# A change to a kernel

A Trainium2 kernel in raw Bass. Each change is traced through the code before it is run; then its result is given, and at the end why.

## The inputs

From the reference program:

~~~python
kernel_name = 'mk_gnn_preln_d1_gnn_r8_a14c38'
_drawn_inputs = setup_inputs
def setup_inputs(seed: int=0):
    np.random.seed(seed)
    _w = jnp.asarray
    def _rec_inputs():
        import jax
        import jax.numpy as jnp
        _gk = jax.random.key(seed)
        x = -0.000202 + 1 * jax.random.normal(jax.random.fold_in(_gk, 1), (6250, 128), jnp.float32)
        _s = jax.random.randint(jax.random.fold_in(_gk, 2), (50000,), 0, 6250, jnp.int32)
        _d = jax.random.randint(jax.random.fold_in(_gk, 3), (50000,), 0, 6250, jnp.int32)
        _loop = jnp.arange(6250, dtype=jnp.int32)
        src = jnp.concatenate([_s, _d, _loop])
        dst = jnp.concatenate([_d, _s, _loop])
        _o = jnp.argsort(dst, stable=True)
        src = src[_o]
        dst = dst[_o]
        edge_attr_128 = -8.16379e-05 + 0.999858 * jax.random.normal(jax.random.fold_in(_gk, 12), (106250, 128), jnp.float32)
        return (x, src, dst, edge_attr_128)
    x, src, dst, edge_attr_128 = _rec_inputs()
    def _L0_gnn_setup():
        import jax, jax.numpy as jnp
        import numpy as np
        N_NODES = 6250
        N_EDGES = 100000
        F_X = 128
        F_E = 128
        HIDDEN = 512
        F_OUT = 128
        key = jax.random.key(seed)
        k1, k2, k3, k4, k5, k6 = jax.random.split(key, 6)
        nodes = jax.random.normal(k1, (N_NODES, F_X), dtype=jnp.float32)
        edge_attr = jax.random.normal(k2, (N_EDGES, F_E), dtype=jnp.float32)
        senders = jax.random.randint(k3, (N_EDGES,), 0, N_NODES, dtype=jnp.int32)
        receivers = jax.random.randint(k4, (N_EDGES,), 0, N_NODES, dtype=jnp.int32)
        W1 = jax.random.normal(k5, (F_E + F_X, HIDDEN), dtype=jnp.float32) * (1.0 / np.sqrt(F_E + F_X))
        b1 = jnp.zeros((HIDDEN,), dtype=jnp.float32)
        W2 = jax.random.normal(k6, (HIDDEN, F_OUT), dtype=jnp.float32) * (1.0 / np.sqrt(HIDDEN))
        b2 = jnp.zeros((F_OUT,), dtype=jnp.float32)
        return {'nodes': nodes, 'edge_attr': edge_attr, 'senders': senders, 'receivers': receivers, 'W1': W1, 'b1': b1, 'W2': W2, 'b2': b2}
    _L0_gnn_all = _L0_gnn_setup()
    _L0_gnn_in = {k: v for k, v in _L0_gnn_all.items() if k in ('W1', 'b1', 'W2', 'b2')}
    del _L0_gnn_all
    return {'x': x, 'src': src, 'dst': dst, 'edge_attr_128': edge_attr_128, 'L0_gnn_W1': _L0_gnn_in['W1'], 'L0_gnn_b1': _L0_gnn_in['b1'], 'L0_gnn_W2': _L0_gnn_in['W2'], 'L0_gnn_b2': _L0_gnn_in['b2']}
def setup_inputs(seed=0):
    import zlib
    import numpy as np
    out = dict(_drawn_inputs(seed))
    spreads = {'L0_gnn_b1': (0.0, 0.1), 'L0_gnn_b2': (0.0, 0.1)}
    factors = {}
    for name, (base, spread) in spreads.items():
        noise = np.random.default_rng([zlib.crc32(name.encode()), seed]).standard_normal(out[name].shape)
        drawn = base * np.exp(spread * noise) if base else spread * noise
        out[name] = jnp.asarray(drawn.astype(out[name].dtype))
    for name, factor in factors.items():
        out[name] = (out[name] * factor).astype(out[name].dtype)
    return out
~~~

## The kernel

This version passes the check below. Parts that the changes do not touch are left out, as marked.

~~~python
from contextlib import ExitStack
import concourse.bass as bass
from concourse import mybir
P = 128
F32 = mybir.dt.float32
F32R = mybir.dt.float32r
I32 = mybir.dt.int32
ALU = mybir.AluOpType
ACT = mybir.ActivationFunctionType
AX_X = mybir.AxisListType.X
G = 3
CHUNK = P * G
W = 32
TILES = 4
ROUND = TILES * CHUNK
RING = 8
HOTS = 8
BLOCK = 2 * P
SLACK = 3 * CHUNK
WIDE = 512
CLEARS = 8
def graph_layer(nc, x, dst, edge_attr, W1, b1, W2, b2, out):
    N, F = x.shape
    E = edge_attr.shape[0]
    H = W1.shape[1]
    HT = H // P
    MEAN = E // N
    FULL = E // CHUNK
    REST = E - FULL * CHUNK
    GR = 7
    KREST = REST // GR
    NR = FULL // TILES
    NROUNDS = NR + 1
    NB = -(-N // BLOCK)
    NLAST = N - (NB - 1) * BLOCK
    NWIDE = -(-(N + W) // WIDE)
    CC = FULL - 2 * P
# ... lines 38 to 45 left out
    for b in range(NB - 1):
        assert ROUND * rounds_by(b) - SLACK >= MEAN * BLOCK * (b + 1) or rounds_by(b) == NROUNDS
    ROUNDS = [list(range(rounds_by(b - 1) if b else 0, rounds_by(b))) for b in range(NB)]
    assert max(len(r) for r in ROUNDS) <= 4
    def chunks_of(r):
        return [FULL] if r == NR else list(range(r * TILES, (r + 1) * TILES))
    def chunks_by(b):
# ... lines 53 to 69 stand in the diff
            return ctx.enter_context(nc.sbuf_tensor(name, shape, dt))
        def sem(name):
            return ctx.enter_context(nc.semaphore(name))
        edges = sb("edges", [P, RING, TILES * G * F])
        aggT = sb("aggT", [P, NWIDE * WIDE])
        hT_hi = sb("hT_hi", [P, N], F32R)
        hT_lo = sb("hT_lo", [P, N], F32R)
        xs = sb("xs", [P, NB, 2 * F])
        onehot = sb("onehot", [P, HOTS, TILES * G, W])
        relA = sb("relA", [P, CHUNK])
        relB = sb("relB", [P, CHUNK])
# ... lines 81 to 84 left out
        colA = sb("colA", [P, 8])
        colB = sb("colB", [P, 8])
        colC = sb("colC", [CC, 8])
        colD = sb("colD", [1, 8])
        limit = sb("limit", [P, 3])
        base_tab = sb("base_tab", [1, NROUNDS * TILES], I32)
# ... lines 91 to 93 left out
        ident = sb("ident", [P, P])
        sums = sb("sums", [P, 2, 4 * F])
        w1 = sb("w1", [P, 2, H])
# ... lines 97 to 100 left out
        w2 = sb("w2", [P, HT, F])
        b1_row = sb("b1_row", [HT, P])
        b1_col = sb("b1_col", [P, HT])
# ... lines 104 to 113 left out
        outrow = sb("outrow", [P, 2, 2 * F])
        early = hidden[:, :, :].rearrange("p t n -> p (t n)").bitcast(I32)
        dstA = early[:, 0:CHUNK]
        dstB = early[:, CHUNK:2 * CHUNK]
        dstC = early[0:CC, 2 * CHUNK:3 * CHUNK]
        dstD = early[0:1, 3 * CHUNK:3 * CHUNK + REST]
# ... lines 120 to 124 left out
        bank = [ctx.enter_context(nc.psum_tensor(f"bank{i}", [P, 512], F32)) for i in range(8)]
# ... lines 126 to 128 left out
        hid_ps = [bank[3], bank[4], bank[6], bank[7]]
        out_ps = bank[5]
        row_ps = bank[5]
# ... lines 132 to 137 stand in the diff
        b2_landed = sem("b2_landed")
        w1_landed = sem("w1_landed")
        w2_landed = sem("w2_landed")
        edges_landed = [sem(f"edges_landed{i}") for i in range(RING)]
# ... lines 142 to 146 left out
        agg_cleared = sem("agg_cleared")
        rel_ready = sem("rel_ready")
        rel_turned = sem("rel_turned")
        rel_copied = sem("rel_copied")
        bases_turned = sem("bases_turned")
        bases_ready = sem("bases_ready")
        overrun_ready = sem("overrun_ready")
        overrun_turned = sem("overrun_turned")
# ... lines 155 to 167 left out
        b1_ready = sem("b1_ready")
# ... lines 169 to 175 left out
        hidden_summed = sem("hidden_summed")
        hidden_ready = sem("hidden_ready")
        out_summed = sem("out_summed")
        out_added = sem("out_added")
        over_read = sem("over_read")
        stored = sem("stored")
        vec_step = sem("vec_step")
        wide_rel_ready = sem("wide_rel_ready")
        wide_turned = sem("wide_turned")
        wide_copied = sem("wide_copied")
# ... lines 186 to 190 left out
        rounds_v = edge_attr[0:FULL * CHUNK, :].rearrange("(r t p g) f -> p r t (g f)", p=P, g=G, t=TILES)
        chunks_v = edge_attr[0:FULL * CHUNK, :].rearrange("(c p g) f -> p c (g f)", p=P, g=G)
        rest_v = edge_attr[FULL * CHUNK:E, :].rearrange("(p g) f -> p (g f)", g=GR)
        x_v = x[0:(NB - 1) * BLOCK, :].rearrange("(b p j) f -> p b (j f)", p=P, j=2)
        x_last_v = x[(NB - 1) * BLOCK:N, :].rearrange("(p j) f -> p (j f)", j=2)
        out_v = out[0:(NB - 1) * BLOCK, :].rearrange("(b p j) f -> p b (j f)", p=P, j=2)
# ... lines 197 to 199 left out
        def _(sp):
            def load(r):
                if r >= RING:
                    sp.wait_ge(round_summed, r - RING + 1)
                slot = r % RING
                if r == NR:
                    sp.dma_start(edges[0:KREST, slot, 0:GR * F], rest_v).then_inc(edges_landed[slot], 16)
                else:
                    sp.dma_start(edges[:, slot, :].rearrange("p (t n) -> p t n", t=TILES),
                                 rounds_v[:, r, :, :]).then_inc(edges_landed[slot], 16)
            def load_x(b):
                if b - 3 >= 4:
                    sp.wait_ge(x_landed[b % 4], 16 * ((b - 3) // 4))
                sp.dma_start(xs[:, b, :], x_v[:, b, :]).then_inc(x_landed[b % 4], 16)
            def store(n, s):
                sp.wait_ge(out_added, n + 1)
                bs = blocks_of(s)
# ... lines 217 to 241 stand in the diff
            sp.wait_ge(flag_ready, 1)
            again = sp.value_load(flag[0:1, 0:1], min_val=0, max_val=1)
            with sp.If(again > 0):
                with sp.Fori(0, FULL) as c:
                    sp.wait_ge(wide_summed, c * NWIDE + 1)
# ... lines 247 to 254 stand in the diff
        @block.gpsimd
        def _(pool):
            def spread(b):
                w, par = width(b), b % 2
                pool.wait_ge(stats_ready, b + 1)
                if b >= 2:
                    pool.wait_ge(xn_ready, b - 1)
                nc.gpsimd.tensor_scalar(var[0:w, par, :], meanvar[0:w, par, :, 1], 1e-5, None,
                                        ALU.add).then_inc(var_ready, 1)
# ... lines 264 to 270 left out
            nc.gpsimd.memset(ident[:, :], 0.0).then_inc(const_step, 1)
            nc.gpsimd.iota(iota_i[:, 0:WIDE], [[1, WIDE]], base=0, channel_multiplier=0).then_inc(iota_i_ready, 1)
            for i in range(3):
                nc.gpsimd.iota(limit_i[:, i:i + 1], [[0, 1]], base=i * P * CHUNK - SLACK,
                               channel_multiplier=CHUNK).then_inc(const_step, 1)
            nc.gpsimd.memset(power[:, :], -0.5).then_inc(const_step, 1)
            pool.wait_ge(const_step, 5)
            nc.gpsimd.affine_select(out=ident[:, :], in_=ident[:, :], compare_op=ALU.not_equal, fill=1.0,
# ... lines 279 to 298 stand in the diff
                if b >= 2:
                    act.wait_ge(h_turned, b - 1)
                for j in range(2):
                    ins = nc.scalar.activation(xn[0:w, par, j, :], xs[0:w, b, j * F:(j + 1) * F], ACT.Relu,
                                               bias=shift[0:w, par, j:j + 1], scale=rstd[0:w, par, j:j + 1])
                ins.then_inc(xn_ready, 1)
            def h_out(b):
                w = width(b)
                act.wait_ge(h_turned, b + 1)
                nc.scalar.activation(hT_hi[:, b * BLOCK:b * BLOCK + 2 * w], tr_ps[:, 0:2 * w],
                                     ACT.Copy).then_inc(hT_hi_ready, 1)
            def copy_sums(k):
                act.wait_ge(round_summed, rounds_by(k))
                if k >= 2:
                    act.wait_ge(sums_turned, k - 1)
                rows, n = (W, F) if k == NB - 1 else (P, len(ROUNDS[k]) * F)
                nc.scalar.activation(sums[0:rows, k % 2, 0:n], sums_ps[0:rows, 0:n], ACT.Copy).then_inc(sums_copied, 1)
            def round_agg(b, added, halves, n):
                act.wait_ge(agg_added, added)
                if not (isinstance(n, int) and n == 0):
                    act.wait_ge(hidden_summed, n * HT)
                nc.scalar.activation(agg_hi[:, halves].rearrange("f (j p) -> f j p", j=2),
                                     aggT[:, bass.ds(b * BLOCK, halves.stop - halves.start)
                                          ].rearrange("f (p j) -> f j p", j=2), ACT.Copy).then_inc(agg_hi_ready, 1)
            def relu(n, s):
                cols = cols_of(s)
                for t in range(HT):
                    act.wait_ge(hidden_summed, n * HT + t + 1)
                    if t == 0 and not (isinstance(n, int) and n == 0):
                        act.wait_ge(out_summed, n)
                    nc.scalar.activation(hidden[:, t, 0:cols], hid_ps[t][:, 0:cols], ACT.Relu,
# ... lines 330 to 353 stand in the diff
            again = act.value_load(flag[0:1, 0:1], min_val=0, max_val=1)
# ... lines 355 to 366 stand in the diff
        def _(dve):
            links = [0]
            def link(ins):
                links[0] += 1
                ins.then_inc(vec_step, 1)
                dve.wait_ge(vec_step, links[0])
            def build(r):
# ... lines 374 to 382 left out
                nc.vector.tensor_tensor(hot, of.unsqueeze(2).to_broadcast([p, n, W]),
                                        iota[0:p, 0:W].unsqueeze(1).to_broadcast([p, n, W]),
# ... lines 385 to 392 stand in the diff
                    dve.wait_ge(x_landed[b % 4], 16 * ((b - 3) // 4 + 1))
                for j in range(2):
                    nc.vector.bn_stats(halves[0:w, par, j, :], xs[0:w, b, j * F:(j + 1) * F]).then_inc(halves_ready, 1)
# ... lines 396 to 398 left out
                for j in range(2):
                    ins = nc.vector.bn_aggr(meanvar[0:w, par, j, :], halves[0:w, par, j, :])
                ins.then_inc(stats_ready, 1)
            def add_b2(b):
                w = width(b)
                dve.wait_ge(xn_ready, b + 1)
                if b == 0:
                    dve.wait_ge(b2_landed, 16)
                r = xs[0:w, b, :].rearrange("p (j f) -> p j f", j=2)
                nc.vector.tensor_tensor(r, r, b2_all[0:w, :].unsqueeze(1).to_broadcast([w, 2, F]),
                                        ALU.add).then_inc(residual_ready, 1)
            def rest_of_h(b):
                w = width(b)
                dve.wait_ge(hT_hi_ready, b + 1)
                cols = slice(b * BLOCK, b * BLOCK + 2 * w)
                nc.vector.tensor_tensor(hT_lo[:, cols], tr_ps[:, 0:2 * w], hT_hi[:, cols].bitcast(F32),
                                        ALU.subtract).then_inc(hT_lo_ready, 1)
            def rest_of_agg(n, b, halves):
                dve.wait_ge(agg_hi_ready, n + 1)
                split = lambda t: t.rearrange("f (j p) -> f j p", j=2)
                nc.vector.tensor_tensor(split(agg_lo[:, halves]),
                                        aggT[:, bass.ds(b * BLOCK, halves.stop - halves.start)
                                             ].rearrange("f (p j) -> f j p", j=2),
                                        split(agg_hi[:, halves].bitcast(F32)), ALU.subtract).then_inc(agg_lo_ready, 1)
            def finish(n, s):
                bs = blocks_of(s)
# ... lines 425 to 442 stand in the diff
                _, bases = nc.values_load_multi_w_load_instructions(
                    base_tab[0:1, first:last], engines=[dve.engine], min_val=0, max_val=N - 1,
                    skip_runtime_bounds_check_because="clamped when written")
                return bases
            def add_sums(k, bases):
                first, last = (chunks_by(k - 1) if k else 0), chunks_by(k)
                dve.wait_ge(sums_turned, k + 1)
                if k:
                    dve.wait_ge(agg_added, first)
                order = list(range(first, last, 2)) + list(range(first + 1, last, 2))
                for n, c in enumerate(order):
                    if c == first + 1:
                        dve.wait_ge(agg_added, first + n)
# ... lines 456 to 462 left out
            def turned_ab(i, done, first=0, last=P):
                nc.vector.tensor_copy(
                    relT[:, i * P + first:i * P + last, :].rearrange("p c g -> p g c"),
                    hid_ps[i][:, 0:G * P].rearrange("p (g c) -> p g c", c=P)[:, :, first:last]).then_inc(done, 1)
            def turned_cd(done):
                nc.vector.tensor_copy(relT[:, 2 * P:FULL, :].rearrange("p c g -> p g c"),
                                      misc_ps[:, 0:G * CC].rearrange("p (g c) -> p g c", c=CC)).then_inc(done, 1)
                nc.vector.tensor_copy(relT_rest[0:KREST, :], misc_ps[0:KREST, 64:64 + GR]).then_inc(done, 1)
            def overrun(col, rel, lim):
                link(nc.vector.tensor_reduce(col[:, 1:2], rel[:, :], AX_X, ALU.max))
                link(nc.vector.tensor_reduce(col[:, 2:3], rel[:, :], AX_X, ALU.min))
                if lim is None:
                    link(nc.vector.tensor_scalar(col[:, 3:4], col[:, 0:1], float(-MEAN), float(FULL * CHUNK - SLACK),
                                                 ALU.mult, ALU.add))
                else:
                    link(nc.vector.scalar_tensor_tensor(col[:, 3:4], col[:, 0:1], float(-MEAN), lim, ALU.mult, ALU.add))
                link(nc.vector.scalar_tensor_tensor(col[:, 4:5], col[:, 2:3], -1.0, col[:, 3:4], ALU.mult, ALU.max))
# ... lines 480 to 486 stand in the diff
            dve.wait_ge(iota_ready, 1)
            for r in ROUNDS[0]:
                build(r)
            turned_ab(0, rel_copied, 4 * TILES, P)
# ... lines 491 to 543 stand in the diff
                    link(nc.vector.tensor_copy(over[:, 1:2], colD[:, 5:6]))
                    dve.wait_ge(over_read, 1)
# ... lines 546 to 555 stand in the diff
            with dve.If(again > 0):
                dve.wait_ge(round_summed, NROUNDS)
                for col, rel in ((colA, relA), (colB, relB), (colC, relC), (colD, relD)):
                    nc.vector.tensor_scalar(rel[:, :], rel[:, :], col[:, 0:1], None, ALU.add).then_inc(wide_rel_ready, 1)
                for j in range(NWIDE):
                    nc.vector.memset(wide_base[:, j:j + 1], float(j * WIDE)).then_inc(wide_rel_ready, 1)
                dve.wait_ge(agg_hi_ready, NB)
                nc.vector.memset(aggT[:, :], 0.0).then_inc(wide_added, 1)
# ... lines 564 to 569 left out
                def wide(c, of, p, g):
                    with dve.Fori(0, NWIDE) as j:
# ... lines 572 to 582 left out
                        win = aggT[:, bass.ds(j * WIDE, WIDE)]
                        nc.vector.tensor_tensor(win, sums_ps[:, :], win, ALU.add).then_inc(wide_added, 1)
                with dve.Fori(0, FULL) as c:
                    wide(c, relT[:, bass.ds(c, 1), :].rearrange("p c g -> p (c g)"), P, G)
                wide(FULL, relT_rest[0:KREST, :], KREST, GR)
                def again_group(n, s):
# ... lines 589 to 596 stand in the diff
        def _(pe):
            def turn_ab(i, rel):
                for g in range(G):
                    ins = nc.tensor.transpose(hid_ps[i][:, g * P:(g + 1) * P], rel[:, g:CHUNK:G], ident[:, :])
                return ins
            def turn_cd():
                for g in range(G):
                    nc.tensor.transpose(misc_ps[:, g * CC:(g + 1) * CC], relC[:, g:CHUNK:G], ident[0:CC, 0:CC])
# ... lines 605 to 618 stand in the diff
                    pe.wait_ge(onehot_ready, r + 1)
                    if r == NR:
                        for g in range(GR):
                            ins = nc.tensor.matmul(sums_ps[0:W, cols], onehot[0:KREST, hots, g, :],
                                                   edges[0:KREST, slot, g * F:(g + 1) * F], start=(g == 0),
                                                   stop=(g == GR - 1))
                    else:
                        for g in range(G):
                            for t in range(TILES):
                                e = t * G + g
                                ins = nc.tensor.matmul(sums_ps[t * W:(t + 1) * W, cols], onehot[:, hots, e, :],
                                                       edges[:, slot, e * F:(e + 1) * F], start=(g == 0),
                                                       stop=(g == G - 1))
                    ins.then_inc(round_summed, 1)
            def turn_sums(k):
                pe.wait_ge(sums_copied, k + 1)
                if k >= 1:
                    pe.wait_ge(agg_added, chunks_by(k - 1))
                rows = W if k == NB - 1 else P
                for i in range(len(ROUNDS[k])):
                    ins = nc.tensor.transpose(turn_ps[:, i * F:i * F + rows], sums[0:rows, k % 2, i * F:(i + 1) * F],
                                              ident[0:rows, 0:rows])
                ins.then_inc(sums_turned, 1)
            def turn_x(b):
                w, par = width(b), b % 2
                pe.wait_ge(xn_ready, b + 1)
                if b >= 1:
                    pe.wait_ge(hT_lo_ready, b)
                for j in range(2):
                    ins = nc.tensor.transpose(tr_ps[:, j * w:(j + 1) * w], xn[0:w, par, j, :], ident[0:w, 0:w])
                ins.then_inc(h_turned, 1)
# ... lines 650 to 661 left out
            def layer1_agg(n, s, done):
                cols = cols_of(s)
                pe.wait_ge(agg_lo_ready, done)
                for t in range(HT):
                    to = slice(t * P, (t + 1) * P)
                    products = ((w1_hi, agg_hi), (w1_hi, agg_lo), (w1_lo, agg_hi))
                    for i, (wt, v) in enumerate(products):
                        ins = nc.tensor.matmul(hid_ps[t][:, 0:cols], wt[:, 0, to], v[:, 0:cols], start=False, stop=(i == 2))
                    ins.then_inc(hidden_summed, 1)
            def layer2(n, s):
                if not (isinstance(n, int) and n == 0):
                    pe.wait_ge(out_added, n)
                pe.wait_ge(hidden_ready, n * HT + HT)
                at = 0
                for i, b in enumerate(blocks_of(s)):
                    w = width(b)
                    for j in range(2):
                        for t in range(HT):
                            ins = nc.tensor.matmul(out_ps[0:w, (2 * i + j) * F:(2 * i + j + 1) * F],
                                                   hidden[:, t, at:at + w], w2[:, t, :], start=(t == 0), stop=(t == HT - 1))
                        at += w
                ins.then_inc(out_summed, 1)
# ... lines 684 to 722 stand in the diff
            pe.wait_ge(flag_ready, 1)
            again = pe.value_load(flag[0:1, 0:1], min_val=0, max_val=1)
            with pe.If(again > 0):
                pe.wait_ge(wide_rel_ready, 4)
                pe.wait_ge(out_added, NS)
                turn_ab(0, relA)
                turn_ab(1, relB)
                turn_cd().then_inc(wide_turned, 1)
                pe.wait_ge(wide_copied, 4)
                nc.tensor.transpose(row_ps[0:1, 0:P], colA[:, 0:1], ident[:, :]).then_inc(wide_summed, 1)
                def wide(c, kp, gs):
                    with pe.Fori(0, NWIDE) as j:
# ... lines 735 to 737 left out
                        for g in range(gs):
                            ins = nc.tensor.matmul(sums_ps[:, :], edges[0:kp, 0, g * F:(g + 1) * F],
                                                   wide_hot[0:kp, g * WIDE:(g + 1) * WIDE], start=(g == 0),
                                                   stop=(g == gs - 1))
                        ins.then_inc(wide_summed, 1)
                with pe.Fori(0, FULL) as c:
                    wide(c, P, G)
                wide(FULL, KREST, GR)
                def again_group(n, s):
# ... lines 747 to 754 stand in the diff
def kernel(**inputs):
    import numpy as _np
# ... lines 757 to 769 left out
~~~

## The check

Each version is built for the chip and then run in the instruction-level simulator with its race detector on. The run must end, and the outputs must be finite and agree with the reference within bounds. A version can fail by a data race, a semaphore race, a deadlock, NaN or inf, wrong values, a read of memory that it has not written, or a refusal by the build. The simulator fills memory that was never written with NaN and refuses most reads of bytes that still belong to an earlier tile.

## Change 1, to the kernel above

~~~diff
--- before.py
+++ after.py
@@ -53,17 +53,29 @@
         return min(rounds_by(b) * TILES, FULL) + (rounds_by(b) == NROUNDS)
     def width(b):
         return NLAST // 2 if isinstance(b, int) and b == NB - 1 else P
-    NS = (NB + 1) // 2
+    ONES = 3
+    NS = (NB + ONES) // 2
+    assert (NB - ONES) % 2 == 0
     def blocks_of(s):
-        if not isinstance(s, int):
-            return [s * 2 - 1, s * 2]
-        return [b for b in (2 * s - 1, 2 * s) if b >= 0]
+        if isinstance(s, int) and s < ONES:
+            return [s]
+        return [s * 2 - ONES, s * 2 - ONES + 1]
     def start_of(s):
-        return s * (2 * BLOCK) - BLOCK if not isinstance(s, int) or s else 0
+        return s * BLOCK if isinstance(s, int) and s < ONES else s * (2 * BLOCK) - ONES * BLOCK
+    def group_of(b):
+        return b if b < ONES else (b + ONES) // 2
+    def group1(k):
+        b = k - 1
+        return group_of(b) if b >= 0 and blocks_of(group_of(b))[-1] == b else None
+    def group2(k):
+        return group1(k - 1)
+    EARLY = ONES
+    FLAG = 11
+    assert group1(FLAG) is not None and group2(FLAG) is None
     def cols_of(s):
         return sum(2 * width(b) for b in blocks_of(s))
     def place(b):
-        first = BLOCK if b and b % 2 == 0 else 0
+        first = BLOCK if b >= ONES and (b - ONES) % 2 else 0
         return slice(first, first + 2 * width(b))
     with ExitStack() as ctx:
         def sb(name, shape, dt=F32):
@@ -132,6 +144,7 @@
         misc_ps = bank[7]
         dst_landed = [sem(f"dst_landed{i}") for i in range(4)]
         x_first_landed = sem("x_first_landed")
+        x_next_landed = sem("x_next_landed")
         x_landed = [sem(f"x_landed{i}") for i in range(4)]
         x_last_landed = sem("x_last_landed")
         b1_landed = sem("b1_landed")
@@ -217,25 +230,34 @@
                 if isinstance(s, int) and s == NS - 1:
                     sp.dma_start(out_v[:, bs[0], :], outrow[:, 0, :]).then_inc(stored, 16)
                     sp.dma_start(out_last_v, outrow[0:width(NB - 1), 1, :]).then_inc(stored, 16)
+                elif len(bs) == 1:
+                    sp.dma_start(out_v[:, s, :], outrow[:, s % 2, :]).then_inc(stored, 16)
                 else:
-                    sp.dma_start(out_v[:, bass.ds(bs[0], len(bs)), :], outrow[:, 0:len(bs), :]).then_inc(stored, 16)
+                    sp.dma_start(out_v[:, bass.ds(bs[0], 2), :], outrow[:, :, :]).then_inc(stored, 16)
             sp.dma_start(dstA[:, :], dst[0:P * CHUNK].rearrange("(c e) -> c e", e=CHUNK)).then_inc(dst_landed[0], 16)
             load(0)
-            sp.dma_start(dstB[:, :], dst[P * CHUNK:2 * P * CHUNK].rearrange("(c e) -> c e", e=CHUNK)
-                         ).then_inc(dst_landed[1], 16)
-            sp.dma_start(dstC[:, :], dst[2 * P * CHUNK:FULL * CHUNK].rearrange("(c e) -> c e", e=CHUNK)
-                         ).then_inc(dst_landed[2], 16)
-            sp.dma_start(dstD[:, :], dst[FULL * CHUNK:E].rearrange("(a e) -> a e", a=1)).then_inc(dst_landed[3], 16)
-            for r in range(1, RING):
+            load(1)
+            sp.dma_start(w1[:, :, :], W1.rearrange("(t p) h -> p t h", p=P)).then_inc(w1_landed, 16)
+            load(2)
+            sp.dma_start(xs[:, 1:3, :], x_v[:, 1:3, :]).then_inc(x_next_landed, 16)
+            load(3)
+            load(4)
+            sp.dma_start(w2[:, :, :], W2.rearrange("(t p) f -> p t f", p=P)).then_inc(w2_landed, 16)
+            for r in range(5, RING):
                 load(r)
             for k in range(NB):
                 if 3 <= k + 3 < NB - 1:
                     load_x(k + 3)
+                if k + 3 == NB - 1:
+                    sp.dma_start(xs[0:NLAST // 2, NB - 1, :], x_last_v).then_inc(x_last_landed, 16)
+                early = k <= EARLY + 1
+                if early and group2(k - 1) is not None:
+                    store(group2(k - 1), group2(k - 1))
                 for r in ROUNDS[k]:
                     if r + RING < NROUNDS:
                         load(r + RING)
-                if k >= 3 and k % 2 == 1:
-                    store((k - 3) // 2, (k - 3) // 2)
+                if not early and group2(k - 1) is not None:
+                    store(group2(k - 1), group2(k - 1))
             store(NS - 2, NS - 2)
             store(NS - 1, NS - 1)
             sp.wait_ge(stored, 16 * (NS + 1))
@@ -247,8 +269,9 @@
                     sp.dma_start(edges[:, 0:1, 0:G * F], chunks_v[:, bass.ds(c, 1), :]).then_inc(wide_landed, 16)
                 sp.wait_ge(wide_summed, FULL * NWIDE + 1)
                 sp.dma_start(edges[0:KREST, 0, 0:GR * F], rest_v).then_inc(wide_landed, 16)
-                store(NS, 0)
-                with sp.Fori(1, NS - 1) as s:
+                for s in range(ONES):
+                    store(NS + s, s)
+                with sp.Fori(ONES, NS - 1) as s:
                     store(NS + s, s)
                 store(2 * NS - 1, NS - 1)
                 sp.wait_ge(stored, 16 * (2 * NS + 2))
@@ -279,20 +302,27 @@
                                     base=0, pattern=[[-1, P]], channel_multiplier=1).then_inc(ident_ready, 1)
             nc.gpsimd.tensor_copy(limit[:, :], limit_i[:, :]).then_inc(limit_ready, 1)
             n = NWIDE * WIDE // CLEARS
-            for i in range(CLEARS):
-                nc.gpsimd.memset(aggT[:, i * n:(i + 1) * n], 0.0).then_inc(agg_cleared, 1)
-                if i < 2:
-                    spread(i)
-            for b in range(2, NB):
+            def clear(first, last):
+                for i in range(first, last):
+                    nc.gpsimd.memset(aggT[:, i * n:(i + 1) * n], 0.0).then_inc(agg_cleared, 1)
+            clear(0, 1)
+            pool.wait_ge(rel_ready, 1)
+            clear(1, 6)
+            pool.wait_ge(rel_ready, 4)
+            spread(0)
+            clear(6, CLEARS)
+            for b in range(1, NB):
                 spread(b)
         @block.scalar
         def _(act):
-            act.dma_start(xs[:, 0:3, :], x_v[:, 0:3, :]).then_inc(x_first_landed, 16)
-            act.dma_start(w1[:, :, :], W1.rearrange("(t p) h -> p t h", p=P)).then_inc(w1_landed, 16)
+            act.dma_start(xs[:, 0, :], x_v[:, 0, :]).then_inc(x_first_landed, 16)
+            act.dma_start(dstB[:, :], dst[P * CHUNK:2 * P * CHUNK].rearrange("(c e) -> c e", e=CHUNK)
+                          ).then_inc(dst_landed[1], 16)
+            act.dma_start(dstC[:, :], dst[2 * P * CHUNK:FULL * CHUNK].rearrange("(c e) -> c e", e=CHUNK)
+                          ).then_inc(dst_landed[2], 16)
+            act.dma_start(dstD[:, :], dst[FULL * CHUNK:E].rearrange("(a e) -> a e", a=1)).then_inc(dst_landed[3], 16)
             act.dma_start(b1_row[:, :], b1.rearrange("(t p) -> t p", p=P)).then_inc(b1_landed, 16)
             act.dma_start(b2_all[:, :], b2.partition_broadcast(P)).then_inc(b2_landed, 16)
-            act.dma_start(w2[:, :, :], W2.rearrange("(t p) f -> p t f", p=P)).then_inc(w2_landed, 16)
-            act.dma_start(xs[0:NLAST // 2, NB - 1, :], x_last_v).then_inc(x_last_landed, 16)
             def normalise(b):
                 w, par = width(b), b % 2
                 act.wait_ge(rstd_ready, b + 1)
@@ -330,24 +360,31 @@
                                          bias=b1_col[:, t:t + 1]).then_inc(hidden_ready, 1)
             act.wait_ge(iota_i_ready, 1)
             nc.scalar.activation(iota[:, :], iota_i[:, 0:WIDE], ACT.Copy).then_inc(iota_ready, 1)
-            normalise(0)
-            normalise(1)
             act.wait_ge(w1_landed, 16)
             nc.scalar.activation(w1_hi[:, :, :], w1[:, :, :], ACT.Copy).then_inc(w1_hi_ready, 1)
-            for k in range(NB):
-                h_out(k)
-                copy_sums(k)
-                if k == 0:
-                    act.wait_ge(rel_turned, 3)
-                    act.wait_ge(rel_copied, 5)
-                    nc.scalar.activation(b1_col[:, :], misc_ps[:, 96:96 + HT], ACT.Copy).then_inc(b1_ready, 1)
-                    act.wait_ge(b1_ready, 1)
-                if k >= 1:
-                    round_agg(k - 1, chunks_by(k - 1), place(k - 1), k // 2)
-                if k % 2 == 1:
-                    relu(k // 2, k // 2)
-                if k + 2 < NB:
-                    normalise(k + 2)
+            normalise(0)
+            act.wait_ge(rel_turned, 3)
+            act.wait_ge(rel_copied, 5)
+            nc.scalar.activation(b1_col[:, :], misc_ps[:, 96:96 + HT], ACT.Copy).then_inc(b1_ready, 1)
+            h_out(0)
+            copy_sums(0)
+            act.wait_ge(b1_ready, 1)
+            for k in range(1, NB):
+                early = k <= EARLY
+                if k >= 2:
+                    h_out(k - 1)
+                if not early:
+                    copy_sums(k)
+                round_agg(k - 1, chunks_by(k - 1), place(k - 1), group_of(k - 1))
+                if group1(k) is not None:
+                    relu(group1(k), group1(k))
+                if k == 1:
+                    normalise(1)
+                if early:
+                    copy_sums(k)
+                if k + 1 < NB:
+                    normalise(k + 1)
+            h_out(NB - 1)
             round_agg(NB - 1, FULL + 1, place(NB - 1), NS - 1)
             relu(NS - 1, NS - 1)
             act.wait_ge(flag_ready, 1)
@@ -355,12 +392,13 @@
             with act.If(again > 0):
                 act.wait_ge(wide_added, FULL * NWIDE + NWIDE + 1)
                 def again_group(n, s):
-                    act.wait_ge(stored, 16 * (NS + 1) if isinstance(s, int) and s == 0 else 16 * (n + 1))
+                    act.wait_ge(stored, 16 * (n + 1))
                     for i, b in enumerate(blocks_of(s)):
                         round_agg(b, FULL + 1, slice(i * BLOCK, i * BLOCK + 2 * width(b)), n)
                     relu(n, s)
-                again_group(NS, 0)
-                with act.Fori(1, NS - 1) as s:
+                for s in range(ONES):
+                    again_group(NS + s, s)
+                with act.Fori(ONES, NS - 1) as s:
                     again_group(NS + s, s)
                 again_group(2 * NS - 1, NS - 1)
         @block.vector
@@ -385,8 +423,10 @@
                                         ALU.is_equal).then_inc(onehot_ready, 1)
             def stats(b):
                 w, par = width(b), b % 2
-                if b < 3:
+                if b == 0:
                     dve.wait_ge(x_first_landed, 16)
+                elif b < 3:
+                    dve.wait_ge(x_next_landed, 16)
                 elif b == NB - 1:
                     dve.wait_ge(x_last_landed, 16)
                 else:
@@ -425,18 +465,20 @@
                 dve.wait_ge(out_summed, n + 1)
                 if isinstance(n, int):
                     dve.wait_ge(residual_ready, min(bs[-1] + 1, NB))
-                    if 1 <= n < NS:
+                    if len(bs) == 1 and 2 <= n < ONES:
+                        dve.wait_ge(stored, 16 * (n - 1))
+                    if len(bs) == 2 and n < NS:
                         dve.wait_ge(stored, 16 * n)
                 if isinstance(s, int) and s == NS - 1:
                     for i, b in enumerate(bs):
                         w = width(b)
                         ins = nc.vector.tensor_tensor(outrow[0:w, i, :], out_ps[0:w, i * 2 * F:(i + 1) * 2 * F],
                                                       xs[0:w, b, :], ALU.add)
+                elif len(bs) == 1:
+                    ins = nc.vector.tensor_tensor(outrow[:, s % 2, :], out_ps[:, 0:2 * F], xs[:, s, :], ALU.add)
                 else:
-                    m = len(bs)
-                    ins = nc.vector.tensor_tensor(outrow[:, 0:m, :],
-                                                  out_ps[:, 0:m * 2 * F].rearrange("p (b f) -> p b f", b=m),
-                                                  xs[:, bass.ds(bs[0], m), :], ALU.add)
+                    ins = nc.vector.tensor_tensor(outrow[:, :, :], out_ps[:, :].rearrange("p (b f) -> p b f", b=2),
+                                                  xs[:, bass.ds(bs[0], 2), :], ALU.add)
                 ins.then_inc(out_added, 1)
             def load_bases(k):
                 first, last = (chunks_by(k - 1) if k else 0), chunks_by(k)
@@ -480,7 +522,6 @@
                 nc.vector.scalar_tensor_tensor(col[:, 5:6], col[:, 1:2], float(-(W - 1)), col[:, 4:5], ALU.add,
                                                ALU.max).then_inc(overrun_ready, 1)
             relative(0, dstA, colA, relA)
-            stats(0)
             dve.wait_ge(rel_turned, 1)
             turned_ab(0, rel_copied, 0, 4 * TILES)
             dve.wait_ge(rel_copied, 1)
@@ -491,53 +532,58 @@
             relative(1, dstB, colB, relB)
             relative(2, dstC, colC, relC)
             relative(3, dstD, colD, relD)
-            stats(1)
+            dve.wait_ge(bases_turned, 1)
+            nc.vector.tensor_scalar(base_tab[:, 0:P], row_ps[0:1, 0:P], 0.0, float(N - 1), ALU.max,
+                                    ALU.min).then_inc(bases_ready, 1)
+            stats(0)
             dve.wait_ge(w1_hi_ready, 1)
             nc.vector.tensor_tensor(w1_lo[:, :, :], w1[:, :, :], w1_hi[:, :, :].bitcast(F32),
                                     ALU.subtract).then_inc(w1_ready, 1)
-            for k in range(NB):
-                if k >= 1:
-                    if k == 1:
-                        dve.wait_ge(agg_cleared, CLEARS)
-                    add_sums(k - 1, bases)
-                rest_of_h(k)
-                if k >= 1:
-                    rest_of_agg(k - 1, k - 1, place(k - 1))
-                if k == 0:
-                    dve.wait_ge(rel_turned, 2)
-                    turned_ab(1, rel_copied)
-                    dve.wait_ge(rel_turned, 3)
-                    turned_cd(rel_copied)
-                    dve.wait_ge(bases_turned, 1)
-                    nc.vector.tensor_scalar(base_tab[:, 0:FULL], row_ps[0:1, 0:FULL], 0.0, float(N - 1), ALU.max,
-                                            ALU.min).then_inc(bases_ready, 1)
-                    nc.vector.tensor_scalar(base_tab[:, FULL:FULL + 1], colD[:, 0:1], 0.0, float(N - 1), ALU.max,
-                                            ALU.min).then_inc(bases_ready, 1)
-                    add_b2(0)
-                    dve.wait_ge(rel_copied, 5)
-                    dve.wait_ge(bases_ready, 2)
+            dve.wait_ge(rel_turned, 2)
+            turned_ab(1, rel_copied)
+            dve.wait_ge(rel_turned, 3)
+            turned_cd(rel_copied)
+            dve.wait_ge(bases_turned, 2)
+            nc.vector.tensor_scalar(base_tab[:, P:FULL], row_ps[0:1, P:FULL], 0.0, float(N - 1), ALU.max,
+                                    ALU.min).then_inc(bases_ready, 1)
+            nc.vector.tensor_scalar(base_tab[:, FULL:FULL + 1], colD[:, 0:1], 0.0, float(N - 1), ALU.max,
+                                    ALU.min).then_inc(bases_ready, 1)
+            rest_of_h(0)
+            dve.wait_ge(rel_copied, 5)
+            build(ROUNDS[1][0])
+            stats(1)
+            dve.wait_ge(bases_ready, 3)
+            bases = load_bases(0)
+            for k in range(1, NB):
+                if k >= 2:
+                    rest_of_h(k - 1)
+                if k == 1:
+                    dve.wait_ge(agg_cleared, CLEARS)
+                add_sums(k - 1, bases)
+                if k == 1:
+                    for r in ROUNDS[1][1:]:
+                        build(r)
+                rest_of_agg(k - 1, k - 1, place(k - 1))
                 if k + 1 < NB:
                     for r in ROUNDS[k + 1]:
                         build(r)
-                if k + 2 < NB:
-                    stats(k + 2)
-                if k + 1 < NB:
-                    add_b2(k + 1)
-                if k == 2:
+                    stats(k + 1)
+                add_b2(k - 1)
+                if k == 6:
                     dve.wait_ge(limit_ready, 1)
                     overrun(colA, relA, limit[:, 0:1])
-                if k == 3:
+                if k == 7:
                     overrun(colB, relB, limit[:, 1:2])
-                if k == 4:
+                if k == 8:
                     overrun(colC, relC, limit[0:CC, 2:3])
                     overrun(colD, relD, None)
-                if k == 5:
+                if k == 9:
                     apart = w1[0:1, 0, 0:FULL - 1]
                     link(nc.vector.tensor_tensor(apart, base_tab[:, 2:FULL + 1], base_tab[:, 0:FULL - 1],
                                                  ALU.subtract))
                     link(nc.vector.tensor_reduce(over[:, 2:3], apart, AX_X, ALU.min))
                     link(nc.vector.tensor_scalar(over[:, 2:3], over[:, 2:3], -1.0, float(W), ALU.mult, ALU.add))
-                if k == 7:
+                if k == FLAG:
                     dve.wait_ge(overrun_turned, 1)
                     nc.vector.tensor_reduce(over[:, 0:1], row_ps[0:1, 0:FULL], AX_X, ALU.max).then_inc(over_read, 1)
                     dve.wait_ge(overrun_ready, 4)
@@ -546,10 +592,12 @@
                     link(nc.vector.tensor_reduce(colD[:, 6:7], over[:, :], AX_X, ALU.max))
                     nc.vector.tensor_scalar(flag[:, :], colD[:, 6:7], 0.0, None, ALU.is_gt).then_inc(flag_ready, 1)
                 bases = load_bases(k)
-                if k >= 2 and k % 2 == 0:
-                    finish((k - 2) // 2, (k - 2) // 2)
+                if group2(k) is not None:
+                    finish(group2(k), group2(k))
+            rest_of_h(NB - 1)
             add_sums(NB - 1, bases)
             rest_of_agg(NB - 1, NB - 1, place(NB - 1))
+            add_b2(NB - 1)
             finish(NS - 1, NS - 1)
             dve.wait_ge(flag_ready, 1)
             again = dve.value_load(flag[0:1, 0:1], min_val=0, max_val=1)
@@ -589,8 +637,9 @@
                     for i, b in enumerate(blocks_of(s)):
                         rest_of_agg(NB + b, b, slice(i * BLOCK, i * BLOCK + 2 * width(b)))
                     finish(n, s)
-                again_group(NS, 0)
-                with dve.Fori(1, NS - 1) as s:
+                for s in range(ONES):
+                    again_group(NS + s, s)
+                with dve.Fori(ONES, NS - 1) as s:
                     again_group(NS + s, s)
                 again_group(2 * NS - 1, NS - 1)
         @block.tensor
@@ -605,14 +654,15 @@
                 for g in range(GR):
                     ins = nc.tensor.transpose(misc_ps[0:KREST, 64 + g:65 + g], relD[0:1, g:REST:GR], ident[0:1, 0:1])
                 return ins
-            def turn_columns(i):
-                nc.tensor.transpose(row_ps[0:1, 0:P], colA[:, i:i + 1], ident[:, :])
+            def turn_column_a(i):
+                return nc.tensor.transpose(row_ps[0:1, 0:P], colA[:, i:i + 1], ident[:, :])
+            def turn_columns_bc(i):
                 nc.tensor.transpose(row_ps[0:1, P:2 * P], colB[:, i:i + 1], ident[:, :])
                 return nc.tensor.transpose(row_ps[0:1, 2 * P:FULL], colC[:, i:i + 1], ident[0:CC, 0:CC])
-            def sum_rounds(k):
-                if k >= 1:
+            def sum_rounds(k, first=0, last=4):
+                if k >= 1 and first == 0:
                     pe.wait_ge(sums_copied, k)
-                for i, r in enumerate(ROUNDS[k]):
+                for i, r in list(enumerate(ROUNDS[k]))[first:last]:
                     slot, hots = r % RING, r % HOTS
                     cols = slice(i * F, (i + 1) * F)
                     pe.wait_ge(edges_landed[slot], 16 * (r // RING + 1))
@@ -684,39 +734,56 @@
             pe.wait_ge(ident_ready, 1)
             pe.wait_ge(rel_ready, 1)
             turn_ab(0, relA).then_inc(rel_turned, 1)
+            turn_column_a(0).then_inc(bases_turned, 1)
+            sum_rounds(0, 0, 2)
+            pe.wait_ge(rel_ready, 2)
+            turn_ab(1, relB).then_inc(rel_turned, 1)
+            pe.wait_ge(rel_ready, 4)
+            pe.wait_ge(b1_landed, 16)
+            nc.tensor.transpose(misc_ps[:, 96:96 + HT], b1_row[:, :], ident[0:HT, 0:HT])
+            turn_cd().then_inc(rel_turned, 1)
+            pe.wait_ge(bases_ready, 1)
+            turn_columns_bc(0).then_inc(bases_turned, 1)
+            sum_rounds(0, 2, 3)
             turn_x(0)
-            for k in range(NB):
-                sum_rounds(k)
-                if k == 0:
-                    pe.wait_ge(rel_ready, 2)
-                    turn_ab(1, relB).then_inc(rel_turned, 1)
-                    pe.wait_ge(rel_ready, 4)
-                    pe.wait_ge(b1_landed, 16)
-                    nc.tensor.transpose(misc_ps[:, 96:96 + HT], b1_row[:, :], ident[0:HT, 0:HT])
-                    turn_cd().then_inc(rel_turned, 1)
-                    turn_columns(0).then_inc(bases_turned, 1)
+            sum_rounds(0, 3, 4)
+            turn_sums(0)
+            for k in range(1, NB):
+                one, two = group1(k), group2(k)
                 if k == 1:
                     pe.wait_ge(w1_ready, 1)
                     pe.wait_ge(rel_copied, 5)
                     pe.wait_ge(b1_ready, 1)
                 if k == 2:
                     pe.wait_ge(w2_landed, 16)
-                    pe.wait_ge(bases_ready, 1)
-                if k == 8:
+                    pe.wait_ge(bases_ready, 2)
+                if k == FLAG + 1:
                     pe.wait_ge(over_read, 1)
-                if k % 2 == 1:
-                    layer1_h(k // 2, k // 2)
-                if k >= 2 and k % 2 == 0:
-                    layer2((k - 2) // 2, (k - 2) // 2)
-                turn_sums(k)
-                if k + 1 < NB:
-                    turn_x(k + 1)
-                if k == 7:
+                if k <= EARLY:
+                    sum_rounds(k, 0, 1)
+                    if two is not None:
+                        layer2(two, two)
+                        sum_rounds(k, 1, 2)
+                    layer1_h(one, one)
+                    layer1_agg(one, one, blocks_of(one)[-1] + 1)
+                    sum_rounds(k, 1 if two is None else 2, 4)
+                    turn_x(k)
+                    turn_sums(k)
+                else:
+                    sum_rounds(k)
+                    if two is not None:
+                        layer2(two, two)
+                    if one is not None:
+                        layer1_h(one, one)
+                    turn_x(k)
+                    turn_sums(k)
+                    if one is not None:
+                        layer1_agg(one, one, blocks_of(one)[-1] + 1)
+                if k == FLAG:
                     pe.wait_ge(overrun_ready, 4)
-                    pe.wait_ge(out_added, 3)
-                    turn_columns(5).then_inc(overrun_turned, 1)
-                if k % 2 == 1:
-                    layer1_agg(k // 2, k // 2, blocks_of(k // 2)[-1] + 1)
+                    pe.wait_ge(out_added, group1(FLAG))
+                    turn_column_a(5)
+                    turn_columns_bc(5).then_inc(overrun_turned, 1)
             layer1_h(NS - 1, NS - 1)
             layer1_agg(NS - 1, NS - 1, NB)
             layer2(NS - 1, NS - 1)
@@ -747,8 +814,9 @@
                     layer1_h(n, s)
                     layer1_agg(n, s, NB + blocks_of(s)[-1] + 1)
                     layer2(n, s)
-                again_group(NS, 0)
-                with pe.Fori(1, NS - 1) as s:
+                for s in range(ONES):
+                    again_group(NS + s, s)
+                with pe.Fori(ONES, NS - 1) as s:
                     again_group(NS + s, s)
                 again_group(2 * NS - 1, NS - 1)
 _INS = ["x", "dst", "edge_attr_128", "L0_gnn_W1", "L0_gnn_b1", "L0_gnn_W2", "L0_gnn_b2"]
~~~

### Trace

1. The hunks in order, with constants N=6250, E=106250, FULL=276, REST=266, NROUNDS=70, NB=25, CC=20.
   - Grouping: `ONES = 3`, so NS=14. `blocks_of`, `start_of`, `place`, `group1` and `group2` change, and `FLAG = 11` is new.
   - New semaphore `x_next_landed`.
   - SP: single-block stores use `outrow[:, s % 2, :]`; loads are reordered; `w1`, `w2`, `xs[:, 1:3]` and the last x move here.
   - Rerun path: three single groups, then a loop from ONES.
   - Pool: `aggT` clears are interleaved with waits on `rel_ready`.
   - ACT: `dstB/C/D` loads, a new prologue, a loop from k=1.
   - DVE: `stats` waits, `finish` with new `stored` waits and `outrow` slots, a split `base_tab` write (`bases_ready` reaches 3), a reordered loop.
   - PE: split column turns in `row_ps` (bank 5), partial `sum_rounds`, a new loop.

2. Do the groups cover everything? Groups 0, 1, 2 are blocks 0, 1, 2; group 3 is [3,4]; group 13 is [23,24]. `place(3)` is 0:256 and `place(4)` starts at 256. `group1(5)` is 3, `group1(4)` is None, `group1(11)` is 6 and `group2(11)` is None, so the asserts hold. SP stores 0 at k=3, 1 at k=4, 2 at k=5, 3 at k=7, 11 at k=23, then 12 and 13. The total is `16 * (NS + 1)` = 240: 13 single increments plus two for the last group. Coverage closes.

3. Rounds: 1536·r − 1152 ≥ 4352·(b+1) gives ROUNDS[0]=0..3, [1]=4..6, [2]=7..9, [3]=10..12, [4]=13..14. `chunks_by(0)`=16, `chunks_by(1)`=28.

4. Is bank 5 raced in the prologue? PE runs `turn_column_a(0)` (`bases_turned`=1); DVE reads 0:P after `wait_ge(bases_turned, 1)` and increments `bases_ready`. PE has `wait_ge(bases_ready, 1)` before `turn_columns_bc(0)`. DVE reads P:FULL after value 2. `layer2(0)` at k=2 follows `wait_ge(bases_ready, 2)`, the increment on the last row read; the third increment reads `colD`. Ordered.

5. Banks 3, 4 and 7: `layer1_h(0)` follows `rel_copied, 5` and `b1_ready, 1`. `rel_copied` counts 2 for block A, 1 for B, 2 for C and D. ACT reads `misc_ps` only after the same count. Closed.

6. Prologue deadlock? DVE `stats(0)` follows all four `relative` calls and `bases_turned` 1; pool `spread(0)` waits `rel_ready` 4 and `stats_ready` 1. ACT makes `w1_hi` before `normalise(0)`, so the DVE wait on `w1_hi_ready` is met. PE sums rounds 0 and 1 from hots built before `relative(1)`. `turn_x(0)` waits `xn_ready` 1, `h_out(0)` follows, and `rest_of_h(0)` follows that. `copy_sums(0)` needs `round_summed` 4, and PE gets there with `sum_rounds(0, 3, 4)` before `turn_sums(0)`. No cycle.

7. k=1. DVE: round 4 is already built, `add_sums(0)` after `sums_turned` 1, builds 5 and 6, then `rest_of_agg(0)` after ACT's `round_agg(0)`, which needs `agg_added` 16. PE: round 4, `layer1_h(0)`, `layer1_agg(0)` at `agg_lo_ready` 1, rounds 5 and 6, `turn_x(1)`. ACT: `relu(0)`, `normalise(1)`, `copy_sums(1)` at `round_summed` 7, `normalise(2)`; DVE's `stats(2)` precedes its end of k=1. PE `turn_sums(1)` gets `sums_copied` 2. It advances.

8. k=2 to 4. PE k=2 runs `layer2(0)` after `hidden_ready` 4, and its `layer1_agg(1)` needs `add_sums(1)`, which needs `sums_turned` 2 from k=1. ACT's `relu(1)` waits `out_summed` 1, already issued. DVE runs `finish(0)` at k=2, `finish(1)` at k=3, `finish(2)` at k=4. PE's `layer2(2)` at k=4 waits `out_added` 2. No cycle there. The body of `layer1_h` and part of `build` are left out.

9. Middle and end: k=6 runs `finish(3)` with `residual_ready` 5, met by `add_b2(4)` at k=5. At k=11 PE waits `out_added` 6, which `finish(5)` supplied at k=10, before column 5 is turned; PE at k=12 waits `over_read`. After the loop `add_b2(24)` precedes `finish(13)`. `xs` block 24 is loaded at SP k=21 and read by `stats(24)` at DVE k=23. Each closes.

10. Now `outrow` and `stored`. Formerly `finish(n)` waited `stored, 16 * n` for every n from 1, so store n−1 had landed before store n could be issued: one store in flight on that semaphore. Now:
   - `finish(0)` writes slot 0 and waits no store.
   - `finish(1)` writes slot 1 and waits no store, since the test is `2 <= n < ONES`.
   - `finish(2)` writes slot 0 after `dve.wait_ge(stored, 16 * (n - 1))`, that is 16.
   - `finish(3)` waits 48, the total of three stores, which is unambiguous.

11. Can store 1 be in flight together with store 0 while `stored >= 16` is awaited? SP k=3 waits `out_added` 1 and issues store 0 `.then_inc(stored, 16)`. It then issues edge loads gated by `round_summed`. At k=4 it waits `out_added` 2 and issues store 1 on the same `stored`. `out_added` 2 comes from `finish(1)`, whose waits are `out_summed` 2 and `residual_ready` 2; none depends on store 0 landing. `store` has no other wait before its DMA, and neither edge nor x loads wait on `stored`.

12. Could the order of the SP queue save it? The Trainium skill's DMA page says completion is not FIFO per issuing engine, and that with two DMAs in flight on one semaphore the later one's early engine completions can fill the count of the earlier. So 16 can be, for example, 10 increments of store 0 and 6 of store 1, while slot 0 is still being read and `finish(2)` overwrites it.

13. Does other code in the kernel guard this shape? `load_x` waits `x_landed[b % 4]` to its full previous count before it issues the next DMA on that semaphore, and `edges_landed` has one semaphore per slot. The two stores of group 13 share `stored`, but only their total is awaited. The intermediate wait of 16 is the only unguarded one.

14. Remaining: in the rerun, ACT waits `16 * (n + 1)` before each group, which keeps one store ahead at most; for n=14 that is 240, the full first pass. The new `stats` waits name the DMAs that bring blocks 0, and 1 to 2. Those close.

15. Weighing: the finding is the wait for 16 in `finish(2)`, which increments of store 0 or store 1 can meet. It rests on missing ordering, whatever the usual timing. The consequent overwrite of `outrow` slot 0 is a data race behind the same wait, but the ambiguous wait itself comes first. No deadlock or wrong index was found. The doubt is whether the detector treats two stores from one queue as ordered. The forecast is a semaphore race.

Verdict before the run: it fails with a semaphore race (chance of passing: 24 in 100).

### Result

The version failed with a semaphore race.

~~~text
SemaphoreRace: DVE (I-1637) waits for semaphore $162 stored >= 16, which can be met by SP (I-89) (incremented it to 16) and also by SP (I-99) (incremented it to 32): on hardware the wait may pass after either.
~~~

## Trying a fix

Step 11 found this fault. DVE I-1637 is the `stored` wait for 16 in `finish(2)`; SP I-89 and I-99 are stores 0 and 1. A repair can order store 1 after store 0's full count; waiting in SP keeps both `outrow` slots and leaves `finish(1)` unblocked.

~~~diff
--- before.py
+++ after.py
@@ -232,4 +232,6 @@
                     sp.dma_start(out_last_v, outrow[0:width(NB - 1), 1, :]).then_inc(stored, 16)
                 elif len(bs) == 1:
+                    if n == 1:
+                        sp.wait_ge(stored, 16)
                     sp.dma_start(out_v[:, s, :], outrow[:, s % 2, :]).then_inc(stored, 16)
                 else:
~~~

Only store 0 can meet SP's wait for 16, and store 1 is issued after it, so the wait in `finish(2)` names store 0. Store 2 follows `out_added` 3, and `finish(3)` awaits the total of 48. Store 0 needs nothing later from SP, so no cycle arises, and no count changes, the rerun's included. The remaining risk is a second fault in the reordered prologue or in left-out lines, hidden by this one. Chance of passing: 84 in 100.

The patched version passed the check.

The run confirms that SP's wait before store 1 removes the reported race, and no second fault appeared; the patched version was not run on a chip. The patch cures the fault and keeps both `outrow` slots. It gives up the overlap of stores 0 and 1, and SP's edge loads queued behind store 1 also wait for store 0. The `n == 1` guard fits `ONES = 3`; more single groups would need it widened.

## Why change 1 failed

The deciding rule is in the Trainium skill's DMA page: two DMAs in flight on one semaphore can fill each other's count, so a partial count names neither. Before the change `finish(n)` waited `stored` for `16 * n` for every n from 1, which kept one such store in flight. On a chip `finish(2)` could overwrite `outrow` slot 0 while store 0 still reads it, so output rows could be wrong (not run).

The trace in hindsight. The forecast was right. Step 11 decided it, and step 12 added the rule on shared counts. Step 13 holds in "The intermediate wait of 16 is the only unguarded one": the pair waits of the first pass, such as `16 * n` = 208 in `finish(13)`, count every store issued up to then. Step 1 is wrong that `group1` and `group2` change: the diff adds them, which does not affect the forecast. Step 8 rested partly on left-out bodies. The result settles the doubt of step 15 about two stores from one queue: the checker does not treat their increments of `stored` as ordered.

To carry over. When a change drops the wait that kept one store in flight on a shared DMA semaphore, check every intermediate wait on it: a partial count can be met by the later store unless each slot has its own semaphore, or the later store is ordered after that wait or after the earlier store's full count, for example by a wait in the issuer.
